# A change to a kernel

A Trainium2 kernel in raw Bass. Each change is traced through the code before it is run; then its result is given, and at the end why.

## The inputs

From the reference program:

~~~python
kernel_name = 'mk_macaron_d2_jaxref_r8_9ea11f'
~~~

The reference program's inputs, by name, type and shape:

~~~text
L0_attn_x: float32 [16, 512, 128]
L0_attn_W_qkv: float32 [384, 128]
L0_attn_W_o: float32 [128, 128]
L0_ffn_base_w: float32 [128, 128]
L0_ffn_base_b: float32 [128]
L0_ffn_gate_w: float32 [10, 128]
L0_ffn_lora_A: float32 [8, 16, 128]
L0_ffn_lora_B: float32 [8, 128, 16]
L1_attn_Wq: float32 [128, 128]
L1_attn_Wf: float32 [128, 128]
L1_attn_Wi: float32 [128, 128]
L1_attn_Wo: float32 [128, 128]
L1_ffn_g_shared: float32 [128]
L1_ffn_W1_s: float32 [2, 128, 512]
L1_ffn_b1_s: float32 [2, 512]
L1_ffn_W2_s: float32 [2, 512, 128]
L1_ffn_b2_s: float32 [2, 128]
L1_ffn_g_routed: float32 [128]
L1_ffn_W1_r: float32 [8, 128, 512]
L1_ffn_b1_r: float32 [8, 512]
L1_ffn_W2_r: float32 [8, 512, 128]
L1_ffn_b2_r: float32 [8, 128]
L1_ffn_centroids: float32 [128, 8]
~~~

## The kernel

This version passes the check below. Parts that the changes do not touch are left out, as marked.

~~~python
from contextlib import ExitStack
import numpy as np
import concourse.bass as bass
from concourse import mybir
ALU = mybir.AluOpType
ACT = mybir.ActivationFunctionType
AX = mybir.AxisListType
F32 = mybir.dt.float32
F32R = mybir.dt.float32r
BF16 = mybir.dt.bfloat16
U32 = mybir.dt.uint32
I32 = mybir.dt.int32
P = 128
NB, SEQ, D = 16, 512, 128
NT = SEQ // P
TILES = NB * NT
# ... lines 17 to 32 left out
class Experts:
# ... lines 34 to 39 left out
    TOKENS = NB * SEQ
# ... lines 41 to 53 left out
        self.before = sb("before", [P, P], BF16)
# ... lines 55 to 69 left out
        nc, R = self.nc, self.RING
# ... lines 71 to 88 left out
        w, R, H = self.w, self.RING, self.HID
# ... lines 90 to 123 left out
def lora_moe_stage(nc, m, name, w, x_dram=None, experts=None):
# ... lines 125 to 128 left out
    with ExitStack() as ctx:
# ... lines 130 to 176 left out
        x_done = sem("x_done")
# ... lines 178 to 272 left out
        def _(pe):
# ... lines 274 to 291 left out
            def outputs(k, n):
                if not is_first(n):
                    pe.wait_ge(x_done, n)
# ... lines 295 to 316 left out
        def _(dve):
# ... lines 318 to 337 left out
                dve.wait_ge(gates_exp, n + 1)
                dve.memset(den[:, :], 0.0)
                for t in range(G):
                    dve.max(top[:, t, :], gexp[:, t, :])
                dve.drain()
                for t in range(G):
                    dve.max_index(idx[:, t, :], top[:, t, :], gexp[:, t, :])
                dve.drain()
                dve.tensor_copy(idxf[:, :, :], idx[:, :, 0:2])
                dve.drain()
                dve.scalar_tensor_tensor(out=tw[:, :, :], in0=idxf[:, :, :], scalar=float(E_TRUE),
                                         in1=top[:, :, 0:2], op0=ALU.is_lt, op1=ALU.mult)
                iota = along(m.iota8[:, :], 1, G)
                for k, hot in enumerate((hot0, hot1)):
                    dve.tensor_tensor(hot[:, :, :], iota, along(idxf[:, :, k], 2, E_TRUE), ALU.is_equal)
                dve.drain()
                dve.tensor_tensor(den[:, :], tw[:, :, 0], tw[:, :, 1], ALU.add)
                dve.drain()
                dve.scalar_tensor_tensor(out=den[:, :], in0=den[:, :], scalar=0.0, in1=den[:, :],
                                         op0=ALU.is_le, op1=ALU.add)
                dve.drain()
                dve.reciprocal(rden[:, :], den[:, :])
                dve.drain()
                dve.scalar_tensor_tensor(out=tw[:, :, :], in0=tw[:, :, :], scalar=2.0,
                                         in1=along(rden[:, :], 2, 2), op0=ALU.mult, op1=ALU.mult)
                dve.drain()
                for k, hot in enumerate((hot0, hot1)):
                    dve.tensor_tensor(hot[:, :, :], hot[:, :, :], along(tw[:, :, k], 2, E_TRUE), ALU.mult)
                dve.drain()
                dve.tensor_tensor(ew[:, :, :], hot0[:, :, :], hot1[:, :, :], ALU.add)
                dve.drain()
                if not is_first(n):
                    dve.wait_ge(zwT_psum, n * 2)
                dve.tensor_tensor(zw[:, :, :].rearrange("p t (e r) -> p t e r", r=RANK),
                                  ps_zg[:, :, 0:P].rearrange("p t (e r) -> p t e r", r=RANK),
                                  along(ew[:, :, :], 3, RANK), ALU.mult).then_inc(zw_ready, 1)
            def residual(n):
                x = x_of[:, bass.ds(n * G + m.first, G), :]
                dve.wait_ge(biased, n + 1)
                dve.wait_ge(y_ready, n + 1)
                dve.scalar_tensor_tensor(out=x, in0=ps_y, scalar=0.5, in1=x, op0=ALU.mult,
                                         op1=ALU.add).then_inc(x_done, 1)
            def body(k, i):
                n = i * 2 + k
                if not is_last(n):
                    moments(n + 1)
                shift_gates(n)
                weigh(n)
                if not is_first(n):
                    residual(n - 1)
            if x_dram is not None:
                dve.memset(m.minus_half[:, :], -0.5)
                dve.memset(m.half[:, :], 0.5)
                dve.memset(x_of[:, 0:m.first, :], 0.0)
                dve.memset(x_of[:, m.first + TILES:m.first + TILES + 2 * NT, :], 0.0)
            moments(0)
            dve.wait_ge(weights_in, n_weights)
            dve.tensor_scalar(bias[:, :], bias[:, :], 0.5, None, ALU.mult)
            dve.drain()
            steps(dve, body)
            residual(PASSES - 1)
        running.close()
        retire(nc, sems + (experts.sems if experts is not None else []))
def attention_stage(nc, m, name, w):
    H, DH = 16, 8
    N = SEQ
    SCALE = DH ** -0.5
    RUNS = ((0, 0, 3), (1, 3, 2), (2, 5, 1))
    TERMS = 6
    K_QK = TERMS * DH
    K_ALL = K_QK + 3
    ROWS = P // 2
    GROUPS = H // 4
    HALF = H // 2
    side_of = lambda h: h % 2
    FILLS = ([(w, (h,)) for w in range(2) for h in range(4)] + [(2, (0, 2)), (2, (1, 3)), (3, (0, 2, 4, 6)), (3, (1, 3, 5, 7))]
             + [(w, (h,)) for w in range(2) for h in range(4, 8)] + [(2, (4, 6)), (2, (5, 7))])
    SCORES = [FILLS[l ^ 1] for l in range(len(FILLS))]
    RING = len(FILLS)
    UNITS = 2 * RING
# ... lines 418 to 427 stand in the diff
        def sb(n, shape, dt=F32):
            return ctx.enter_context(nc.sbuf_tensor(f"{name}_{n}", shape, dt))
        def sem(n):
            sems.append(ctx.enter_context(nc.semaphore(f"{name}_{n}")))
            return sems[-1]
        w_proj = sb("w_proj", [P, 4, P])
        w_v = sb("w_v", [P, P])
        w_o = sb("w_o", [P, P])
        cos = sb("cos", [P, N])
        sin = sb("sin", [P, N])
        ident_b = sb("ident_b", [P, P], BF16)
        mask_qk = sb("mask_qk", [P, 2, P + ROWS], BF16)
        mask_kq = sb("mask_kq", [P, 2, P + ROWS], BF16)
        stats = sb("stats", [P, NT, 6])
        mv = sb("mv", [P, NT, 2])
        var_eps = sb("var_eps", [P, NT])
        rstd = sb("rstd", [P, NT])
        xn = sb("xn", [P, NT, P])
        xT = sb("xT", [P, N])
        rot = [sb("q_rot", [P, N]), sb("k_rot", [P, N])]
        rot_sin = [sb("q_rot_sin", [P, N]), sb("k_rot_sin", [P, N])]
        spread = nc.dram_tensor(f"{name}_spread", (2, 2, TERMS, 2, 2, DH, HALF // 2, N), BF16, kind="Internal").ap()
        parts = [sb("qparts", [P, 3, N], BF16), sb("kparts", [P, 3, N], BF16)]
        v_new = sb("v_new", [P, NT, P])
        qs = [sb(f"qs{k}", [P, H // 2, N], BF16) for k in range(2)]
        ks = [sb(f"ks{k}", [P, H // 2, N], BF16) for k in range(2)]
        v_aug = [sb(f"v_aug{k}", [P, NT, H, V_W]) for k in range(2)]
        rowmax = sb("rowmax", [P, NT, H])
        mparts = [sb(f"mparts{f}", [P, NT, P], BF16) for f in range(2)]
        mT = [sb(f"mT{f}", [3 * HALF, N], BF16) for f in range(2)]
        probs = sb("probs", [P, RING, N])
        oT = sb("oT", [P, N])
        inv = sb("inv", [P, NT, 4])
        o_tok = sb("o_tok", [P, NT, P])
        o_tokT = sb("o_tokT", [P, N])
        zero = sb("zero", [P, NT, HALF])
        junk = sb("junk", [P, 4])
        weights_in = sem("weights_in")
        stacks_set = [sem(f"stacks_set{k}") for k in range(2)]
        var_ready = sem("var_ready")
        rstd_ready = sem("rstd_ready")
        xn_ready = sem("xn_ready")
        xT_psum = sem("xT_psum")
        xT_ready = sem("xT_ready")
        proj_psum = sem("proj_psum")
        rope_read = sem("rope_read")
        rot_used = sem("rot_used")
        parts_out = [sem(f"parts_out{side}") for side in range(2)]
        v_psum = sem("v_psum")
        v_read = sem("v_read")
        v_ready = sem("v_ready")
        stack_in = [sem(f"stack_in{f}") for f in range(2)]
        score_psum = sem("score_psum")
        max_read = sem("max_read")
        mparts_ready = sem("mparts_ready")
        mT_psum = sem("mT_psum")
        mT_ready = sem("mT_ready")
        m_in = [sem(f"m_in{f}") for f in range(2)]
        exp_psum = sem("exp_psum")
        exp_ready = sem("exp_ready")
        pv_done = sem("pv_done")
        o_read = sem("o_read")
        oT_psum = sem("oT_psum")
        o_norm = sem("o_norm")
        o_tokT_psum = sem("o_tokT_psum")
        o_tokT_ready = sem("o_tokT_ready")
        out_psum = sem("out_psum")
        x_done = sem("x_done")
        ps_exp = [m.psum[:, 0, :], m.psum[:, 1, :]]
        ps_score = [m.psum[:, 2, :], m.psum[:, 3, :], m.psum[:, 4, :]]
        ps_o = m.psum[:, 5, :]
        is_first = lambda n: isinstance(n, int) and n == 0
        score_bank = lambda n, j: (ps_score + ps_exp)[j % 5] if is_first(n) else ps_score[j % 3]
        ps_a, ps_b = m.psum[:, 6, :], m.psum[:, 7, :]
        tiles = lambda bank: bank.rearrange("p (t c) -> p t c", c=P)
        ps_mT = m.psum[:, 6, 0:N // 2].bitcast(BF16)
        x_of = m.x
        BODIES = NB // 2
        BLOCKS = 2 * 2
        PARTS = 16 * len(RUNS)
# ... lines 508 to 511 left out
        def _(sp):
# ... lines 513 to 532 left out
            def maxima(f, k, n):
                sp.wait_ge(mT_ready, n * 2 + (f + 1))
# ... lines 535 to 555 left out
            for f in range(2):
                sp.wait_ge(stack_in[f], 16 * BLOCKS * (NB + 2))
            sp.wait_ge(m_in[0], 32 * (NB + 1))
            sp.wait_ge(m_in[1], 32 * NB)
# ... lines 560 to 604 left out
            split(2, 1)
            for f in range(2):
                pool.memset(mparts[f][:, :, 3 * HALF:P], 0.0)
            pool.memset(zero[:, :, :], 0.0)
            pool.drain()
            split_maxima(0, 0)
            with pool.Fori(0, BODIES) as i:
                for k in range(2):
                    split_maxima(1, i * 2 + k)
                    inverse_std(i * 2 + (k + 3))
                    split(i * 2 + (k + 3), i * 2 + (k + 2))
                    split_maxima(0, i * 2 + (k + 1))
        @block.scalar
        def _(act):
            def turn(count):
                act.wait_ge(xT_psum, count)
                act.activation(xT[:, :], ps_a, ACT.Copy).then_inc(xT_ready, 1)
            def read_v(count):
                act.wait_ge(v_psum, count)
                act.activation(v_new[:, :, :], tiles(ps_a), ACT.Copy).then_inc(v_read, 1)
            act.activation(junk[:, 2:3], m.half[:, 0:1], ACT.Exp).then_inc(exp_ready, 1)
            act.activation(junk[:, 3:4], m.half[:, 0:1], ACT.Exp).then_inc(exp_ready, 1)
            act.activation(junk[:, 1:2], m.half[:, 0:1], ACT.Exp).then_inc(o_read, 1)
            act.drain()
            def values(k):
                act.activation(v_aug[k][:, :, :, 0:DH], v_new[:, :, :].rearrange("p t (h d) -> p t h d", d=DH),
                               ACT.Copy).then_inc(v_ready, 1)
            for s in range(2):
                turn(s + 1)
                read_v(s + 1)
                act.drain()
                if s == 0:
                    act.wait_ge(stacks_set[0], 4)
                    values(0)
            act.wait_ge(stacks_set[1], 4)
            def end_of(s):
                act.wait_ge(pv_done, s * GROUPS + 2)
                act.wait_ge(oT_psum, s * 4 + 1)
                act.activation(oT[:, :], ps_o, ACT.Copy).then_inc(o_read, 1)
            def tokens_of(s):
                act.wait_ge(o_tokT_psum, s + 1)
                act.activation(o_tokT[:, :], ps_a, ACT.Copy).then_inc(o_tokT_ready, 1)
            with act.Fori(0, BODIES) as i:
                for k in range(2):
                    s = i * 2 + k
                    def read_o(g):
                        act.wait_ge(pv_done, s * GROUPS + (g + 3))
                        act.wait_ge(oT_psum, s * 4 + (g + 2))
                        act.activation(oT[:, :], ps_o, ACT.Copy).then_inc(o_read, 1)
                    for j in range(UNITS):
                        f, (kt, heads) = j // RING, FILLS[j % RING]
                        n = len(heads) * width_of(kt)
                        act.wait_ge(exp_psum, s * UNITS + (j + 1))
                        if j % RING == 0:
                            act.wait_ge(pv_done, s * GROUPS + (2 * f + 1))
                        if j % RING == WIDE:
                            act.wait_ge(pv_done, s * GROUPS + (2 * f + 2))
                        act.activation(probs[:, j % RING, 0:n], ps_exp[j % 2][:, 0:n], ACT.Exp,
                                       scale=SCALE).then_inc(exp_ready, 1)
                        if j == A_LAST_O:
                            end_of(s)
                        if j == A_VALUES:
                            values(1 - k)
                        if j == A_TOKENS:
                            tokens_of(s)
                        if j == A_TURN:
                            turn(s + 3)
                        if j == A_V:
                            read_v(s + 3)
                        if j in A_O:
                            read_o(A_O.index(j))
            end_of(NB)
            tokens_of(NB)
        @block.tensor
        def _(pe):
            def turn(count):
                pe.wait_ge(xn_ready, count)
                for t in range(NT):
                    last = pe.transpose(ps_a[:, t * P:(t + 1) * P], xn[:, t, :], m.ident[:, :])
                last.then_inc(xT_psum, 1)
# ... lines 685 to 691 stand in the diff
                pe.matmul(ps_b, w_proj[:, 2 * side + 1, :], xT[:, :], start=True, stop=True).then_inc(proj_psum, 1)
            def values(count):
                pe.wait_ge(rope_read, count * 4)
                for t in range(NT):
                    last = pe.matmul(ps_a[:, t * P:(t + 1) * P], xT[:, t * P:(t + 1) * P], w_v[:, :],
                                     start=True, stop=True)
                last.then_inc(v_psum, 1)
            def products(out, stationary, moving, k, rows, fill, base, tile_of, spread_of):
                w, heads = fill
                n, r = width_of(w), side_of(heads[0])
                for a, hh in enumerate(heads):
                    at = (base + hh) // 2
                    last = pe.matmul(out[:, a * n:(a + 1) * n], stationary[k][r * ROWS:r * ROWS + rows, at, tile_of(w)],
                                     moving[k][r * ROWS:r * ROWS + rows, at, spread_of(w)], start=(a == 0), stop=False)
            def mask(out, table, fill, part, at):
                w, heads = fill
                n, r = width_of(w), side_of(heads[0])
                tile = out[:, 0:len(heads) * n].rearrange("p (a c) -> p a c", c=n)[:, :, at:at + ROWS]
                rows = slice(r * ROWS, (r + 1) * ROWS)
                return pe.matmul(tile, table[rows, part, 0:P], along(table[rows, part, P:P + ROWS], 1, len(heads)),
                                 start=False, stop=(part == 1))
            last_tile = lambda w: slice((NT - 1 - w) * P, (NT - w) * P)
            first_keys = lambda w: slice(0, width_of(w))
            own_tile = lambda w: slice(w * P, (w + 1) * P)
            later = lambda w: slice(w * P, N)
            def score_free(n, j):
                if not is_first(n):
                    pe.wait_ge(max_read, n * UNITS + max(j, min(j + 1, 2)))
                elif j >= 5:
                    pe.wait_ge(max_read, j - 2)
                if j % RING == 0:
                    pe.wait_ge(stack_in[j // RING], n * (16 * BLOCKS) + 16 * BLOCKS)
            def score_products(k, n, j):
                products(score_bank(n, j), qs, ks, k, K_QK, SCORES[j % RING], HALF * (j // RING), last_tile, first_keys)
            def score_mask(n, j, part):
                fill = SCORES[j % RING]
                last = mask(score_bank(n, j), mask_qk, fill, part, width_of(fill[0]) - P + part * ROWS)
                if part == 1:
                    last.then_inc(score_psum, 1)
            def turn_maxima(f, n):
                pe.wait_ge(mparts_ready, n * 2 + (f + 1))
                for t in range(NT):
                    last = pe.transpose(ps_mT[:, t * P:(t + 1) * P], mparts[f][:, t, :], ident_b[:, :])
                last.then_inc(mT_psum, 1)
            def turn_last_o(s):
                pe.wait_ge(o_read, s * 4 + 2)
                for t in range(NT):
                    last = pe.transpose(ps_b[:, t * P:(t + 1) * P], oT[:, t * P:(t + 1) * P], m.ident[:, :])
                last.then_inc(oT_psum, 1)
            def turn_tokens(s):
                pe.wait_ge(o_norm, s * 4 + 1)
                if s < NB:
                    pe.wait_ge(mT_ready, s * 2 + 2)
                for t in range(NT):
                    last = pe.transpose(ps_a[:, t * P:(t + 1) * P], o_tok[:, t, :], m.ident[:, :])
                last.then_inc(o_tokT_psum, 1)
            def project_out(s):
                pe.wait_ge(o_tokT_ready, s + 1)
                for t in range(NT):
                    last = pe.matmul(ps_b[:, t * P:(t + 1) * P], o_tokT[:, t * P:(t + 1) * P], w_o[:, :],
                                     start=True, stop=True)
                last.then_inc(out_psum, 1)
            for k in range(2):
                turn(k + 1)
                if k == 0:
                    pe.wait_ge(weights_in, N_WEIGHTS)
                else:
                    pe.wait_ge(v_read, 1)
                project(0, k + 1)
                project(1, k + 1)
                values(k + 1)
                if k == 0:
                    pe.wait_ge(v_read, 1)
            pe.wait_ge(v_read, 2)
            for j in range(UNITS):
                score_free(0, j)
                score_products(0, 0, j)
                for part in range(2):
                    score_mask(0, j, part)
            turn_maxima(0, 0)
            pe.wait_ge(mT_ready, 1)
            for s in range(NB):
                k = s % 2
                def exponent_free(j):
                    pe.wait_ge(exp_ready, s * UNITS + (j + 1))
                    if j % RING == 0:
                        pe.wait_ge(m_in[j // RING], s * 32 + 32)
                def exponent_products(j):
                    products(ps_exp[j % 2], ks, qs, k, K_ALL, FILLS[j % RING], HALF * (j // RING), own_tile, later)
                def exponent_mask(j, part):
                    last = mask(ps_exp[j % 2], mask_kq, FILLS[j % RING], part, part * ROWS)
                    if part == 1:
                        last.then_inc(exp_psum, 1)
                def weigh(s, g):
                    f, of = g // 2, g % 2
                    pe.wait_ge(exp_ready, s * UNITS + (2 + f * RING + G_END[of]))
                    if g == 0:
                        pe.wait_ge(v_ready, s + 1)
                    pe.wait_ge(o_read, s * 4 + (g + 2))
                    for kt in range(NT):
                        n = width_of(kt)
                        fills = {h: (l, a * n) for l, (w, heads) in enumerate(FILLS) if w == kt
                                 for a, h in enumerate(heads)}
                        for hh in range(4):
                            l, at = fills[4 * of + hh]
                            last = pe.matmul(ps_o[32 * hh:32 * hh + 32, kt * P:N], v_aug[s % 2][:, kt, 4 * g + hh, :],
                                             probs[:, l, at:at + n], start=(kt == 0),
                                             stop=(kt == NT - 1), tile_position=(0, 32 * hh))
                    last.then_inc(pv_done, 1)
                weigh_at = {f * RING + G_END[of] + 2: 2 * f + of for f in range(2) for of in range(2) if 2 * f + of < GROUPS - 1}
                def turn_o(g):
                    pe.wait_ge(o_read, s * 4 + (2 + g + 1))
                    if g > 0:
                        pe.wait_ge(o_norm, s * 4 + (g + 1))
                    else:
                        pe.wait_ge(rope_read, (s + 3) * 4)
                    for t in range(NT):
                        last = pe.transpose(ps_b[:, t * P:(t + 1) * P], oT[:, t * P:(t + 1) * P], m.ident[:, :])
                    last.then_inc(oT_psum, 1)
                for j in range(UNITS):
                    exponent_free(j)
                    exponent_products(j)
                    score_free(s + 1, j)
                    score_products(1 - k, s + 1, j)
                    for part in range(2):
                        exponent_mask(j, part)
                        score_mask(s + 1, j, part)
                    if j == E_WEIGH and s > 0:
# ... lines 820 to 833 stand in the diff
                        project(0, s + 3)
                    if j == E_K:
# ... lines 836 to 841 stand in the diff
                    if j in E_O:
                        turn_o(E_O.index(j))
            weigh(NB - 1, GROUPS - 1)
            pe.wait_ge(o_norm, NB * 4)
            turn_last_o(NB)
            turn_tokens(NB)
            project_out(NB)
        @block.vector
        def _(dve):
            def moments(tile):
                for t in range(NT):
                    dve.bn_stats(stats[:, t, :], x_of[:, tile + (t + m.first), :])
                dve.drain()
                for t in range(NT):
                    dve.bn_aggr(mv[:, t, :], stats[:, t, :])
                dve.drain()
                dve.tensor_scalar(var_eps[:, :], mv[:, :, 1], LN_EPS, None, ALU.add).then_inc(var_ready, 1)
            def normalise_x(tile, count):
                dve.wait_ge(rstd_ready, count)
                for t in range(NT):
                    last = dve.tensor_scalar(xn[:, t, :], x_of[:, tile + (t + m.first), :], mv[:, t, 0:1], rstd[:, t:t + 1],
                                             ALU.subtract, ALU.mult)
                last.then_inc(xn_ready, 1)
            def rotate(side, count, tables=(0, 1)):
                if 0 in tables:
                    dve.wait_ge(proj_psum, count * 2 + (side - 1))
                    if not isinstance(count, int) or count > 1:
                        dve.wait_ge(rot_used, count * 2 + (side - 3))
                    dve.tensor_tensor(rot[side][:, :], ps_a, cos[:, :], ALU.mult).then_inc(rope_read, 1)
                if 1 in tables:
                    dve.tensor_tensor(rot_sin[side][:, :], ps_b, sin[:, :], ALU.mult).then_inc(rope_read, 1)
            def row_max(n, j):
                f, (w, heads) = j // RING, SCORES[j % RING]
                h = f * HALF + side_of(heads[0]) * HALF // 2 + heads[0] // 2
                dve.wait_ge(score_psum, n * UNITS + (j + 1))
                if j % RING == 0 and not is_first(n):
                    dve.wait_ge(mparts_ready, n * 2 + (f - 1))
                dve.tensor_reduce(rowmax[:, NT - 1 - w, h:h + len(heads)],
                                  score_bank(n, j)[:, 0:len(heads) * width_of(w)].rearrange("p (a c) -> p a c", a=len(heads)),
                                  AX.X, ALU.max).then_inc(max_read, 1)
            def read_maxima(f, n):
                dve.wait_ge(mT_psum, n * 2 + (f + 1))
                dve.tensor_copy(mT[f][:, :], ps_mT[0:3 * HALF]).then_inc(mT_ready, 1)
            def normalise(o, channels, count):
                dve.wait_ge(oT_psum, count)
                dve.reciprocal(inv[:, :, :], o[:, :, :, DH])
                dve.drain()
                dve.tensor_tensor(o_tok[:, :, channels].rearrange("p t (h d) -> p t h d", d=DH),
                                  o[:, :, :, 0:DH], along(inv[:, :, :], 3, DH), ALU.mult).then_inc(o_norm, 1)
            o_heads = tiles(ps_b).rearrange("p t (h c) -> p t h c", c=V_W)
            channels_of = lambda g: slice(4 * DH * g, 4 * DH * (g + 1))
            def add_out(s):
                dve.wait_ge(out_psum, s + 1)
                x = x_of[:, bass.ds(s * NT + m.first - NT, NT), :]
                dve.tensor_tensor(x, tiles(ps_b), x, ALU.add).then_inc(x_done, 1)
            dve.memset(rowmax[:, 0, 0:1], 0.0).then_inc(max_read, 1)
            dve.memset(rowmax[:, 0, 1:2], 0.0).then_inc(max_read, 1)
            dve.memset(rowmax[:, 0, 2:3], 0.0).then_inc(x_done, 1)
            dve.memset(rowmax[:, 0, 3:4], 0.0).then_inc(x_done, 1)
            dve.memset(ps_o, 1.0).then_inc(pv_done, 1)
            dve.memset(oT[:, 0:1], 0.0).then_inc(pv_done, 1)
            dve.memset(o_tok[:, :, :], 0.0).then_inc(oT_psum, 1)
            dve.drain()
            for s in range(2):
                moments(s * NT)
                normalise_x(s * NT, s + 1)
                if s == 0:
                    set_stacks(dve, 0)
                    dve.wait_ge(weights_in, N_WEIGHTS)
                rotate(0, s + 1)
                rotate(1, s + 1)
            set_stacks(dve, 1)
            for j in range(UNITS):
                row_max(0, j)
            read_maxima(0, 0)
            with dve.Fori(0, BODIES) as i:
                for k in range(2):
                    s = i * 2 + k
                    for j in range(UNITS):
                        row_max(s + 1, j)
                        if j == 1:
                            moments((s + 2) * NT)
                        if j == V_LAST_O:
                            normalise(o_heads, channels_of(3), s * 4 + 2)
                        if j == V_MAXIMA:
# ... lines 927 to 934 stand in the diff
                            rotate(1, s + 3, (j - V_K,))
# ... lines 936 to 941 stand in the diff
            add_out(NB)
        running.close()
        retire(nc, sems)
def expert_stage(nc, m, name, ex, out=None):
    G = NT
    S = TILES // G
    N = G * P
    E_S, E_R, C, HID = ex.E_S, ex.E_R, ex.C, ex.HID
    SHARED = S * E_S
    BLOCKS = ex.BLOCKS
    UNITS = SHARED + BLOCKS
    GROUPS = S // 2
    X_RING, XS_RING, IN_RING, W_RING, ROW_RING, OUT_RING = 6, 9, 4, 3, 3, 6
    LINE = ex.LINE
    PASS = 8
    item_of = lambda u: u // E_S if u < SHARED else S + u - SHARED
    last_unit = lambda q: E_S * q + E_S - 1 if q < S else SHARED + q - S
    turn_at = {r: (3 * (r - 1) + 1) // 2 if r else -1 for r in range(S)}
    tile_turned = {u: r for r, u in turn_at.items()}
    logits_at = {turn_at[r] + 1: r for r in range(S)}
    exp_at = {turn_at[2 * g + 1] + 2: g for g in range(GROUPS)}
    best_at = {turn_at[2 * g + 1] + 3: g for g in range(GROUPS)}
    rank_at = {turn_at[2 * g + 1] + 5: g for g in range(GROUPS)}
    moments_at = {r - 3: r for r in range(3, S)}
    prepare_at = {turn_at[r] - 2: r for r in range(2, S)}
    normalise_at = {turn_at[r] - 1: r for r in range(2, S)}
    totals_at = max(rank_at) + 1
    misc = sorted([(u, "logits", r) for u, r in logits_at.items()] + [(u, "rank", g) for u, g in rank_at.items()]
                  + [(totals_at, "totals", 0)])
    misc_count = {(kind, n): k for k, (_, kind, n) in enumerate(misc)}
    assert len({u for u, _, _ in misc}) == len(misc) and totals_at < SHARED
    with ExitStack() as ctx:
        sems = []
        def sb(n, shape, dt=F32):
            return ctx.enter_context(nc.sbuf_tensor(f"{name}_{n}", shape, dt))
        def sem(n):
            sems.append(ctx.enter_context(nc.semaphore(f"{name}_{n}")))
            return sems[-1]
        w_shared = sb("w_shared", [P, E_S, ex.ROW], F32R)
        w_ring = sb("w_ring", [P, W_RING, ex.ROW], F32R)
        zeros = sb("zeros", [P, G, LINE])
        stats = sb("stats", [P, G, 6])
        mv = sb("mv", [P, TILES, 2])
        var_eps = sb("var_eps", [P, S, 2, G])
        inv = sb("inv", [P, S, 2, G])
        shift = sb("shift", [P, S, G])
        ratio = sb("ratio", [P, S, G])
        rms = sb("rms", [P, S, G])
        keep = sb("keep", [P, S, G])
        keep_shift = sb("keep_shift", [P, S, G])
        b2_sum = sb("b2_sum", [P, 1])
        xs = sb("xs", [P, XS_RING, G, LINE])
        xT = sb("xT", [P, 2, N])
        xTh = sb("xTh", [P, X_RING, N], F32R)
        xTl = sb("xTl", [P, X_RING, N], F32R)
        x_in = sb("x_in", [P, IN_RING, G, LINE])
        logit = sb("logit", [P, 2 * G, E_R])
        score = sb("score", [P, 2 * G, E_R])
        ssum = sb("ssum", [P, 2 * G])
        top = sb("top", [P, 2 * G, 8])
        idx = sb("idx", [P, 2 * G, 8], U32)
        best = sb("best", [P, 2 * G, 2])
        gk = ex.gk
        hot = sb("hot", [P, 2, 2 * G, E_R], BF16)
        hot_both = sb("hot_both", [P, 2 * G, E_R], BF16)
        hot_count = sb("hot_count", [P, E_R])
        counts = sb("counts", [P, 2, E_R], BF16)
        place = sb("place", [P, 2 * G, E_R])
        chosen = sb("chosen", [P, 2, 2 * G, E_R])
        place_of = sb("place_of", [P, 2, 2 * G])
        rows = sb("rows", [P, GROUPS, 2, 2 * G], U32)
        total = sb("total", [P, E_R])
        over = sb("over", [P, E_R, 16])
        blocks = sb("blocks", [P, E_R])
        upto = sb("upto", [P, E_R, E_R])
        block_end = sb("block_end", [P, E_R])
        block_start = sb("block_start", [P, E_R])
        per_block = sb("per_block", [P, 3, BLOCKS, E_R])
        expert_at = sb("expert_at", [P, BLOCKS])
        rows_before = sb("rows_before", [P, BLOCKS])
# ... lines 1022 to 1057 left out
        x_done = sem("x_done")
# ... lines 1059 to 1073 left out
        with nc.Block() as block:
# ... lines 1075 to 1254 left out
            def _(pe):
# ... lines 1256 to 1316 left out
                def turn_out(q):
                    pe.wait_ge(yT_ready, q + 1)
                    if q >= 1:
                        if q <= S:
                            pe.wait_ge(x_done, q)
# ... lines 1322 to 1361 left out
            def _(dve):
# ... lines 1363 to 1500 left out
                def residual(i):
                    dve.wait_ge(outT_psum, i + 1)
                    dve.wait_ge(x_scaled, i + 1)
                    dve.scalar_tensor_tensor(out=x_tiles(i), in0=tiles(ps_out), scalar=0.5, in1=x_tiles(i), op0=ALU.mult,
                                             op1=ALU.add).then_inc(x_done, 1)
# ... lines 1506 to 1559 left out
def gla_stage(nc, m, name, w, ex):
# ... lines 1561 to 1565 left out
    with ExitStack() as ctx:
# ... lines 1567 to 1635 left out
        def _(sp):
# ... lines 1637 to 1639 left out
            for s in range(NB):
# ... lines 1641 to 1648 left out
        BODIES = NB // 2
# ... lines 1650 to 1748 left out
        def _(pe):
# ... lines 1750 to 1819 left out
            output(0, NB, (0, 1, 2, 3))
        @block.vector
        def _(dve):
# ... lines 1823 to 1895 left out
            residual(NB)
# ... lines 1897 to 1905 left out
        m.psum = ctx.enter_context(nc.psum_tensor("psum", [P, 8, PSUM_BANK], F32))
# ... lines 1907 to 1989 left out
def kernel(**inputs):
# ... lines 1991 to 1997 left out
    out = nc.dram_tensor("out_0", (NB, SEQ, D), F32, kind="ExternalOutput").ap()
    build(nc, c, out)
    return run_bass_kernel_spmd(nc, [arrays], core_ids=[0]).results[0]["out_0"]
~~~

## The check

Each version is built for the chip and then run in the instruction-level simulator with its race detector on. The run must end, and the outputs must be finite and agree with the reference within bounds. A version can fail by a data race, a semaphore race, a deadlock, NaN or inf, wrong values, a read of memory that it has not written, or a refusal by the build. The simulator fills memory that was never written with NaN and refuses most reads of bytes that still belong to an earlier tile.

## Change 1, to the kernel above

~~~diff
--- before.py
+++ after.py
@@ -418,10 +418,10 @@
     G_END = (12, RING)
     WIDE = 10
     width_of = lambda w: (NT - w) * P
-    E_WEIGH, E_LAST_O, E_MAXIMA, E_TOKENS, E_OUT, E_TURN, E_Q, E_K, E_V, E_HALF = 1, 5, 5, 8, 10, 11, 13, 17, 22, 29
-    A_LAST_O, A_VALUES, A_TOKENS, A_TURN, A_V = 2, 6, 9, 12, 24
-    V_LAST_O, V_MAXIMA, V_NORM, V_OUT, V_Q, V_K, V_HALF_READ = 6, 7, 8, 11, 14, 18, 31
-    E_O, A_O, V_O = (21, 30, 41), (16, 26, 38), (23, 32, 43)
+    E_WEIGH, E_LAST_O, E_MAXIMA, E_TOKENS, E_OUT, E_TURN, E_Q, E_K, E_V, E_HALF = 1, 5, 7, 23, 28, 10, 12, 16, 20, 29
+    A_LAST_O, A_VALUES, A_TOKENS, A_TURN, A_V = 2, 6, 24, 11, 21
+    V_LAST_O, V_MAXIMA, V_NORM, V_OUT, V_Q, V_K, V_HALF_READ = 6, 8, 8, 29, 13, 17, 31
+    E_O, A_O, V_O = (25, 32, 41), (16, 27, 38), (26, 34, 43)
     V_W = 32
     with ExitStack() as ctx:
         sems = []
@@ -685,7 +685,7 @@
             def project(side, count):
                 if side == 0:
                     pe.wait_ge(xT_ready, count)
-                    pe.wait_ge(x_done, count)
+                    pe.wait_ge(x_done, count - (1 if count > 2 else 0))
                 else:
                     pe.wait_ge(rope_read, count * 4 - 2)
                 pe.matmul(ps_a, w_proj[:, 2 * side, :], xT[:, :], start=True, stop=True)
@@ -820,14 +820,10 @@
                         weigh(s - 1, GROUPS - 1)
                     if j in weigh_at:
                         weigh(s, weigh_at[j])
+                    if j == E_LAST_O:
+                        turn_last_o(s)
                     if j == E_MAXIMA:
                         turn_maxima(1, s)
-                    if j == E_LAST_O:
-                        turn_last_o(s)
-                    if j == E_TOKENS:
-                        turn_tokens(s)
-                    if j == E_OUT:
-                        project_out(s)
                     if j == E_TURN:
                         turn(s + 3)
                     if j == E_Q:
@@ -836,6 +832,10 @@
                         project(1, s + 3)
                     if j == E_V:
                         values(s + 3)
+                    if j == E_TOKENS:
+                        turn_tokens(s)
+                    if j == E_OUT:
+                        project_out(s)
                     if j == E_HALF:
                         pe.wait_ge(v_read, s + 3)
                         turn_maxima(0, s + 1)
@@ -927,8 +927,6 @@
                             read_maxima(1, s)
                         if j == V_NORM:
                             normalise_x((s + 2) * NT, s + 3)
-                        if j == V_OUT:
-                            add_out(s)
                         if j in (V_Q, V_Q + 1):
                             rotate(0, s + 3, (j - V_Q,))
                         if j in (V_K, V_K + 1):
@@ -936,6 +934,8 @@
                         if j in V_O:
                             g = V_O.index(j)
                             normalise(o_heads, channels_of(g), s * 4 + (g + 3))
+                        if j == V_OUT:
+                            add_out(s)
                         if j == V_HALF_READ:
                             read_maxima(0, s + 1)
             normalise(o_heads, channels_of(3), NB * 4 + 2)
~~~

### Trace

1. The diff, in order.
   - Constants: PE, ACT and DVE slots move. E_MAXIMA 7, E_TURN 10, E_Q/E_K/E_V 12/16/20, E_TOKENS 23, E_OUT 28, E_O (25,32,41); A_TURN 11, A_V 21, A_TOKENS 24, A_O (16,27,38); V_MAXIMA 8, V_Q 13, V_K 17, V_OUT 29, V_O (26,34,43).
   - `project`: the x_done wait drops by one for count > 2.
   - PE body: turn_last_o precedes turn_maxima; turn_tokens (bank 6) and project_out (bank 7) follow values.
   - DVE body: `add_out` (reads bank 7) follows the V_O block.

2. Sizes. FILLS has 8+4+8+2 = 22 entries, so RING = 22 and UNITS = 44. weigh_at is {14:0, 24:1, 36:2}. exp_ready starts at 2, so exp j of pass s leaves s*44+j+3; `exponent_free(j)` waits s*44+j+1, which covers exp j-2. max_read also starts at 2; for j ≥ 2 `score_free(s+1,j)` waits (s+1)*44+j, which covers row_max j-3.

3. Does any moved slot form a cycle? At s=0, PE 10 needs xn_ready 3 from DVE 8, after moments at DVE 1. PE 12 needs xT_ready 3 from ACT 11, fed by PE 10. PE 16 needs rope_read 10 from DVE 13 and 14, fed by PE 12. PE 20 needs rope_read 12 from DVE 17 and 18. ACT 21 needs v_psum 3 from PE 20. PE 28 needs o_tokT_ready 1 from ACT 24, fed by PE 23. DVE 29 needs out_psum 1 from PE 28. Each producer has an earlier slot, so no cycle appears.

4. Does the reduced x_done wait hang or miscount? x_done starts at 2, and add_out(s) leaves s+3. project(0,s+3) now waits s+2, meaning add_out(s-1). At s=0 that is 2, at s=7 it is 9, at s=15 it is 17; all are reachable. The prologue counts 1 and 2 keep their values. Add_out(s) now comes after this projection, so the lower count matches its new place.

5. Bank 6, early part. turn_maxima(1,s) at PE 7 writes ps_mT; DVE 8 reads it, then normalise_x raises xn_ready, for which turn(s+3) waits. DVE queue order puts the read first, though the mT_ready wait itself now comes only at PE 23. This is thinner than before, but DVE is a strict FIFO and the later signal follows the copy.

6. Bank 6, late part. values(s+3) at PE 20 writes ps_a. ACT runs `read_v(s + 3)` after exp 21, reading `tiles(ps_a)` and raising v_read. Then turn_tokens(s) at PE 23 writes ps_a. Which wait orders the read before that write? `turn_tokens` waits o_norm s*4+1 and mT_ready s*2+2. At s=0, exponent_free(23) waits exp_ready 24, reached by exp 21, and read_v is issued after exp 21. score_free(1,23) waits max_read 67, row_max 20. The printed v_read wait in this loop is at E_HALF = 29, after the write. Nothing makes PE wait for read_v. The same numbers shift by 44 at s=7 and s=15.

7. Bank 7 after turn_o(0) at PE 25. DVE normalise(g=0) reads `o_heads` of ps_b after row_max 26. project_out(s) at PE 28 overwrites ps_b. It waits o_tokT_ready s+1 (ACT 24), while exponent_free(28) covers exp 26 and score_free covers row_max 25. None includes o_norm s*4+2. A second unordered read and write follows.

8. Bank 7 after project_out. add_out(s) on DVE follows row_max 29. turn_o(1) at PE 32 waits o_read s*4+4 and o_norm s*4+2, the latter from DVE 26; score_free(32) covers only row_max 29. add_out's x_done is not waited for until the next projection. A third gap.

9. o_tok and o_tokT: does normalise(g=0) overwrite tokens before turn_tokens reads? It waits oT_psum s*4+3 from PE 25, after PE 23, and matmuls complete in program order per the Trainium skill's TensorE page. Closed. turn_maxima(0,s+1) at PE 29 overwrites bank 6 after project_out waited on tokens_of, so that read is closed too.

10. The Trainium skill's PSUM page says that two engines on one bank and quadrant at once collide without arbitration. Steps 6 to 8 leave three such pairs unordered, in every pass; step 6 comes first, at PE slot 23 of pass 0. No cycle or shape fault precedes it, so the forecast is a race on ps_a between ACT's value read and PE's token transpose.

Verdict before the run: it fails with a data race (chance of passing: 4 in 100).

### Result

The version failed with a data race.

~~~text
PsumBankConflict: PSUM bank conflict (core 0): PE WRITE(psum) and the earlier Activation READ(psum) both use PSUM bank 6, partitions 0-31, and nothing orders them: the earlier instruction is Activation instruction #139 and engine PE is only synchronized with Activation instructions through #138.
Prior Instruction I-2684 : ACT Activation wait:S[attn_v_psum]>=R[Activation_tmp_2681] out=[dt.float32@attn_v_new_set:[[512, 128], [1, 512]]] in=[dt.float32@psum_set+3072:[[4096, 128], [1, 512]], 0, 1, 0] func=ActivationFunctionType.Copy  update:S[attn_v_read]++1
Current Instruction I-3992 :  PE Matmult wait:S[attn_mT_ready]>=2 out=[dt.float32@psum_set+3072:[[4096, 128], [1, 128]]] in=[dt.float32@ident_set:[[128, 128], [1, 128]], dt.float32@attn_o_tok_set:[[512, 128], [1, 128]]] start_tensor_calc=True stop_tensor_calc=True is_transpose=True tile_size=(128, 128) tile_position=(0, 0) 
~~~

## Trying a fix

Step 6 found this: prior I-2684 is `read_v` reading bank 6 and raising `attn_v_read`; current I-3992 is `turn_tokens` writing it behind `attn_mT_ready` >= 2. PE is synchronized through Activation #138, not #139. Steps 7 and 8 need waits too.

~~~diff
--- before.py
+++ after.py
@@ -743,4 +743,5 @@
                 if s < NB:
                     pe.wait_ge(mT_ready, s * 2 + 2)
+                    pe.wait_ge(v_read, s + 3)
                 for t in range(NT):
                     last = pe.transpose(ps_a[:, t * P:(t + 1) * P], o_tok[:, t, :], m.ident[:, :])
@@ -804,4 +805,5 @@
                     if g > 0:
                         pe.wait_ge(o_norm, s * 4 + (g + 1))
+                        pe.wait_ge(x_done, s + 3)
                     else:
                         pe.wait_ge(rope_read, (s + 3) * 4)
@@ -836,4 +838,5 @@
                         turn_tokens(s)
                     if j == E_OUT:
+                        pe.wait_ge(o_norm, s * 4 + 2)
                         project_out(s)
                     if j == E_HALF:
~~~

`v_read` reaches s+3 at ACT 21 before PE 23, `o_norm` reaches s*4+2 at DVE 26 before PE 28, and `x_done` reaches s+3 at DVE 29 before PE 32, so every wait has an earlier producer. The calls for NB outside the loop skip the new waits, whose counts would never arrive. Left-out SP and Pool code could still hide a dependence on the old slots, but the printed bank uses all close. Chance of passing: 88 in 100.

The patched version passed the check.

The pass shows the race gone and the three waits reachable in every pass of the simulator; the patched version was not run on a chip. The patch cures the fault, and the new slots and the lower `x_done` count stay. The hunks for `o_norm` and `x_done` were not run alone. At g = 2 the `x_done` wait asks nothing new. Each wait also holds back the PE instructions queued behind it.

## Why change 1 failed

The deciding rule is on the Trainium skill's PSUM page: two engines on one bank and quadrant need an order. In the first kernel tokens ran at PE 8: the previous pass's `pe.wait_ge(v_read, s + 3)` at `E_HALF` 29 (for pass 0, `pe.wait_ge(v_read, 2)` before the loop) covered the older read, and the new one came later. By that page a chip does not arbitrate: an overlap raises an error and spoils reads. A chip is exposed to this wherever the two accesses overlap in time (not run).

The trace in hindsight. The forecast was right, and step 6 decided it. Its shift of 44 is per pass, so its `exp_ready` and `max_read` counts shift by 308 at s=7 and by 660 at s=15.

The message settles step 6 only. Steps 7 and 8 name further faults that it does not reach. They hold on a recount of the printed waits. The patched version orders both, but no run showed either fault by itself.

Step 5 holds too: the order before `turn(s + 3)` rests on `xn_ready`, raised after `read_maxima(1, s)` in the DVE queue. Step 3 did not follow the Pool side of `rstd_ready` and `rot_used`, whose lines are left out, but the patched version keeps the same slots and ran to its end.

To carry over. When slots of a software pipeline that share a PSUM bank are reordered, list the bank's reads and writes in the new order and check that each access is ordered after the earlier accesses by other engines to the same quadrants, by a wait on their completion or on a signal that follows it, since a wait kept from the old order may name an older access.
